# A change to a kernel

A Trainium2 kernel in raw Bass. Each change is traced through the code before it is run; then its result is given, and at the end why.

## The inputs

From the reference program:

~~~python
kernel_name = 'mk_gnn_resnorm_d2_gnn_r8_c6bc2f'
~~~

The reference program's inputs, by name, type and shape:

~~~text
x: float32 [6250, 128]
src: int32 [100000]
dst: int32 [100000]
edge_attr_32: float32 [100000, 32]
edge_weight1: float32 [100000, 1]
node_vec1: float32 [6250, 1]
L0_gnn_W: float32 [128, 128]
L0_gnn_b: float32 [128]
L1_gnn_w_src: float32 [128, 128]
L1_gnn_b_src: float32 [128]
L1_gnn_w_dst: float32 [128, 128]
L1_gnn_fc_w1: float32 [32, 64]
L1_gnn_fc_b1: float32 [64]
L1_gnn_fc_w2: float32 [64, 64]
L1_gnn_fc_b2: float32 [64]
L1_gnn_fc_w3: float32 [64, 128]
L1_gnn_fc_b3: float32 [128]
L1_gnn_w_sep: float32 [128, 256]
L1_gnn_b_sep: float32 [256]
L1_gnn_alpha_dot: float32 [1, 8, 16]
L1_gnn_w_proj: float32 [128, 128]
L1_gnn_b_proj: float32 [128]
~~~

## The kernel

This version passes the check below. Parts that the changes do not touch are left out, as marked.

~~~python
import numpy as np
from contextlib import ExitStack
N_NODES, N_EDGES, C = 6250, 100000, 128
P = 128
NB = (N_NODES + P - 1) // P
NP = NB * P
GE = 512
TPG = GE // P
NG = (N_EDGES + GE - 1) // GE
EP = NG * GE
NT = EP // P
NSB, GPS = 14, 14
# ... lines 13 to 15 left out
WIN = 64
HOLD, LAG = 16, 17
NW = NP + WIN
# ... lines 19 to 24 stand in the diff
DEG_STEPS = NT // DEG_T
HALF = NP // (NG // 2)
DP = NP * 8 // P
BIG = 1.0e30
LN_EPS = 1e-5
assert NSB * GPS == NG and NCH * CB == NB and DEG_STEPS * DEG_T == NT and HALF * (NG // 2) == NP and C % HALF == 0
assert (WB_ACT + WB_DVE + WB_POOL) * WB == NG and DP * P == NP * 8
def build(nc, a, out):
    import concourse.bass as bass
    from concourse import mybir
    f32, bf16, i32 = mybir.dt.float32, mybir.dt.bfloat16, mybir.dt.int32
    ALU, ACT, AX = mybir.AluOpType, mybir.ActivationFunctionType, mybir.AxisListType
    ds = bass.ds
# ... lines 38 to 43 stand in the diff
    sem = lambda name: top.enter_context(nc.semaphore(name))
    with top:
        acc = sbuf("acc", [P, 2, NW], f32)
        g_nodes = acc[:, 1, 0:NP].rearrange("p (b c) -> p b c", c=C)
        x1_nodes = sbuf("x1_nodes", [P, NB, C], f32)
        hold = sbuf("hold", [P, HOLD, GE], f32)
        gcn_acc = hold[:].rearrange("p a b -> p (a b)")[:, 0:NW]
        ratio8 = hold[:].rearrange("p a b -> p (a b)")
        src_i = sbuf("src_i", [P, NT + TPG], i32)
        dst_rel = sbuf("dst_rel", [P, NT + 2 * TPG], f32)
        win_i = sbuf("win_i", [P, NG + 2], i32)
        win_f = sbuf("win_f", [P, NG + 2], f32)
        last_f = sbuf("last_f", [P, NG], f32)
        win_iota = sbuf("win_iota", [P, NG + 2], f32)
        iota_i = sbuf("iota_i", [P, P], i32)
        iota_f = sbuf("iota_f", [P, P], f32)
# ... lines 60 to 65 left out
        slot_prev = sbuf("slot_prev", [P, 2, NG], f32)
        max_first = sbuf("max_first", [GPS * H, NSB], f32)
        max_last = sbuf("max_last", [GPS * H, NSB], f32)
        idx = sbuf("idx", [P, 4 * TPG], i32)
        gath = sbuf("gath", [P, 4, TPG, C], f32)
        onehot = sbuf("onehot", [P, 2, TPG, WIN], f32)
        mrad = sbuf("mrad", [P, 2, GE], f32)
        w_gcn = sbuf("w_gcn", [P, C], f32)
        w_sd = sbuf("w_sd", [P, 2 * C], f32)
        w1_bd = sbuf("w1_bd", [P, 2, P], f32)
        w2_bd = sbuf("w2_bd", [P, P], f32)
        w3_2 = sbuf("w3_2", [P, C], f32)
# ... lines 78 to 80 left out
        w_proj = sbuf("w_proj", [P, C], f32)
        b_gcn, b_src, b_proj = (sbuf(n, [P, C], f32) for n in ("b_gcn", "b_src", "b_proj"))
        b1_2, b2_2, b3, b_alpha, b_alpha_half, b_value = (sbuf(n, [P, 1], f32) for n in (
            "b1_2", "b2_2", "b3", "b_alpha", "b_alpha_half", "b_value"))
        neg_edge = sbuf("neg_edge", [GPS * H, GE + 1], f32)
        h_to_hv = sbuf("h_to_hv", [H, P], f32)
# ... lines 87 to 94 stand in the diff
            lo_b = sbuf("lo_b", [P, NT], bf16, st)
            iota_rep = sbuf("iota_rep", [P, P, DEG_T], bf16, st)
            hi_b = sbuf("hi_b", [P, NT], bf16, st)
            last_i = sbuf("last_i", [P, NG], i32, st)
            lo_hot = sbuf("lo_hot", [P, 2, P, DEG_T], bf16, st)
            hi_hot = sbuf("hi_hot", [P, 2, NB, DEG_T], bf16, st)
            xT = sbuf("xT", [P, CC], f32, st)
            attr = sbuf("attr", [P, 2, P], f32, st)
            ea_row = sbuf("ea_row", [P, 2, GE], f32, st)
            h1 = sbuf("h1", [P, 2 * P], f32, st)
            h2 = sbuf("h2", [P, 2 * P], f32, st)
        with ExitStack() as st:
            stage = sbuf("stage", [P, CC], f32, st)
# ... lines 108 to 110 left out
            std, rstd, shift = (sbuf(n, [P, CB], f32, st) for n in ("std", "rstd", "shift"))
            with ExitStack() as st3:
                xc = sbuf("xc", [P, CB, C], f32, st3)
                x1T = sbuf("x1T", [P, CC], f32, st3)
                ms_out = sbuf("ms_out", [P, 2, CB, C], f32, st3)
                md_rest = sbuf("md_rest", [P, CB, C], f32, st3)
                md_parts = sbuf("md_parts", [P, 2, CB, 3, C], bf16, st3)
            with ExitStack() as st5:
                scaled = sbuf("scaled", [P, CC], f32, st5)
                out_c = sbuf("out_c", [P, 2, CB, C], f32, st5)
                expand = sbuf("expand", [GPS * H, GPS, P], f32, st5)
                mrg = [sbuf(f"merge_{n}", [P, NG], f32, st5) for n in range(12)]
# ... lines 123 to 128 stand in the diff
            md_lz = sbuf("md_lz", [P, 2, C], bf16, st)
            hotT = sbuf("hotT", [P, 2, GE], bf16, st)
            msg = sbuf("msg", [P, 2, GE], f32, st)
            pre = sbuf("pre", [P, 2, GE], f32, st)
            tanh = sbuf("tanh", [P, 2, GE], f32, st)
            act_a = sbuf("act_a", [P, 2, GE], f32, st)
            wval = sbuf("wval", [P, 2, GE], f32, st)
            wts = sbuf("wts", [P, 2, TPG, H], f32, st)
            scores = sbuf("scores", [P, TPG, GPS * H], f32, st)
            seg_row = sbuf("seg_row", [GPS * H, GE], i32, st)
            fwd = sbuf("fwd", [GPS * H, GE], f32, st)
            seg_max = sbuf("seg_max", [GPS * H, GE], f32, st)
# ... lines 141 to 143 left out
        ps = top.enter_context(nc.psum_tensor("psum", [P, 8, 512], f32))
        psflat = ps[:].rearrange("p b n -> p (b n)")
        s_in = sem("s_inputs_loaded")
        s_const = sem("s_pool_constants")
        s_prep = sem("s_vector_prepared")
        s_xT = sem("s_xT_loaded")
        s_xw = sem("s_xw_product")
        s_xw_copied = sem("s_xw_copied")
        s_hot = sem("s_degree_onehots")
        s_in0, s_w0 = sem("s_dst_loaded"), sem("s_w_gcn_loaded")
        s_deg = sem("s_degree_products")
        s_sqrt, s_dis, s_g = sem("s_degree_sqrt"), sem("s_dis"), sem("s_g")
        s_gtab = sem("s_g_table_stored")
        s_idx = sem("s_indices_copied")
        s_g1 = [sem(f"s_pass1_rows_{j}") for j in range(4)]
        s_in1, s_ea = ([sem(f"s_{n}_{j}") for j in range(2)] for n in ("features_loaded", "edge_weights_loaded"))
        s_st1 = [sem(f"s_radial_stored_{j}") for j in range(2)]
        s_hot1, s_sum1, s_acc1 = sem("s_onehot1"), sem("s_sum1"), sem("s_acc1")
        s_l1, s_a1, s_l2, s_a2, s_l3, s_rad = (sem(n) for n in (
            "s_mlp1", "s_silu1", "s_mlp2", "s_silu2", "s_mlp3", "s_radial"))
        s_stage, s_t1, s_xin, s_x1, s_t2, s_x1T, s_mm, s_mso, s_mdo, s_mdp, s_x1c = (sem(n) for n in (
            "s_staged", "s_sums_turned", "s_x_chunk", "s_x1_chunk", "s_x1_turned", "s_x1T",
            "s_tables_product", "s_ms_ready", "s_md_ready", "s_md_parts", "s_x1_kept"))
        s_mst, s_mdt, s_padded = sem("s_ms_table_stored"), sem("s_md_table_stored"), sem("s_md_table_padded")
        s_zero = sem("s_acc_zeroed")
        s_ln1, s_ln2 = sem("s_ln_variance"), sem("s_ln_sqrt")
        s_g2 = [sem(f"s_pass2_rows_{j}") for j in range(2)]
        s_dst2, s_md2, s_rad2 = ([sem(f"s_{n}_loaded_{j}") for j in range(2)] for n in ("dst_row", "md_rows", "radial"))
        s_hotT, s_x, s_m, s_sepa, s_sepv, s_pre, s_held, s_u, s_sc = (sem(n) for n in (
            "s_hotT", "s_msg_sum", "s_msg", "s_alpha", "s_value", "s_pre", "s_held", "s_act", "s_scores"))
        s_v, s_agg, s_accd = sem("s_weighted"), sem("s_aggregated"), sem("s_accumulated")
        s_seg, s_sccopy, s_turn, s_shift, s_exp, s_back, s_p = (sem(n) for n in (
            "s_segment_rows", "s_scores_copied", "s_scores_turned", "s_shifted", "s_exp", "s_p_turned", "s_p"))
        s_mx, s_mxe, s_me, s_tot, s_wb = (sem(n) for n in (
# ... lines 178 to 183 stand in the diff
            "s_norm_steps", "s_ln_scales", "s_y_summed", "s_md_high_part", "s_md_middle_part", "s_md_rest", "s_weights_packed",
            "s_weights_inverted", "s_weights_unpacked", "s_weights_spread", "s_scaled", "s_totals_ready"))
        s_v_own, s_a_own, s_p_own = sem("s_vector_own"), sem("s_scalar_own"), sem("s_pool_own")
# ... lines 187 to 189 left out
        loads = [
            (src_i[:], a["srcE"]),
            (win_i[:], a["first"].partition_broadcast(P)), (last_i[:], a["last"].partition_broadcast(P)),
            (w_sd[:, 0:C], a["w_src"]), (w_sd[:, C:2 * C], a["w_dst"]),
# ... lines 194 to 206 left out
        def node_rows(tab, c):
            return tab[0:NP, :].rearrange("(b p) c -> p b c", p=P)[:, ds(c * CB, CB), :]
        def wait_past(eng, sem_, n):
            if not (isinstance(n, int) and n <= 0):
                eng.wait_ge(sem_, n)
        def write_back(eng, copy, first, end):
            with eng.Fori(first, end) as i:
# ... lines 214 to 219 stand in the diff
                    for j in range(2):
                        step(b, pair * 2 + j, pair, j, *parts)
            for k in range(4):
                step(0, k, k // 2, k % 2, True, k >= 1, k >= 2, False, None)
            pairs(0, 2, PPS, True, True, True, False, None)
            for k in range(6):
                step(1, k, k // 2, k % 2, True, True, True, k >= LAG - GPS, k if k < 4 else None)
            pairs(1, 3, PPS, True, True, True, True, None)
            with eng.Fori(2, NSB) as b:
# ... lines 229 to 236 left out
        def _(sp):
# ... lines 238 to 240 left out
            for dst, src in loads:
                sp.dma_start(dst, src).then_inc(s_in, 16)
            sp.wait_ge(s_const, 1)
            for dst, src in placed:
                sp.dma_start(dst, src).then_inc(s_in, 16)
# ... lines 246 to 249 left out
            sp.dma_start(g_tab.rearrange("(b p) c -> p b c", p=P), g_nodes).then_inc(s_gtab, 16)
            def load_attr(g, j):
                sp.dma_start(attr[:, j, :], a["attrT"][:, ds(g * P, P)]).then_inc(s_in1[j], 16)
            def load_ea(g, j):
                sp.dma_start(ea_row[:, j, :], a["ea_row"][:, ds(g * GE, GE)].partition_broadcast(P)).then_inc(s_ea[j], 16)
# ... lines 255 to 268 left out
            sp.dma_start(md_tab[NP:NW], zeros[:]).then_inc(s_padded, 16)
            def tables(c):
                sp.wait_ge(s_mso, c + 1)
                sp.sem_inc(s_store_seen, 1)
                wait_past(sp, s_mst, c * 16)
                sp.dma_start(node_rows(ms_tab, c), ms_out[:, ds(c % 2, 1)].rearrange("p o b c -> p (o b) c")).then_inc(s_mst, 16)
                sp.wait_ge(s_mdp, c + 1)
                sp.sem_inc(s_store_seen, 1)
                wait_past(sp, s_mdt, c * 16)
                sp.dma_start(md_tab[0:NP].rearrange("(b p) n c -> p b (n c)", p=P)[:, ds(c * CB, CB), :],
                             md_parts[:, ds(c % 2, 1)].rearrange("p o b n c -> p (o b) (n c)")).then_inc(s_mdt, 16)
            tables(0)
            with sp.Fori(1, NCH) as c:
                tables(c)
            sp.wait_ge(s_mst, 16 * NCH)
            sp.wait_ge(s_mdt, 16 * NCH)
# ... lines 285 to 290 stand in the diff
                w = sp.value_load(win_i[0:1, ds(g, 1)], min_val=0, max_val=NP - 1)
                sp.dma_start(md_hm[:, j, :], md_tab[ds(w, WIN), 0:2, :].rearrange("r n c -> n r c")).then_inc(s_md2[j], 16)
                sp.dma_start(md_lz[0:WIN, j, :], md_tab[ds(w, WIN), 2, :]).then_inc(s_md2[j], 16)
            def load_rad(g, j):
                sp.dma_start(mrad[:, j, :], rad_tab[ds(g, 1), :, :]).then_inc(s_rad2[j], 16)
            def next_loads(g, j):
                sp.wait_ge(s_hotT, g + 1)
                load_dst(g + 2, j)
                sp.wait_ge(s_x, g + 1)
# ... lines 300 to 302 left out
            def seg_load(b):
                rows = a["dst_row"][:, ds(b * (GPS * GE), GPS * GE)].rearrange("o (g e) -> g o e", g=GPS)
                sp.dma_start(seg_row[:], rows.broadcast_to([GPS, H, GE])).then_inc(s_seg, 16)
# ... lines 306 to 313 left out
            with sp.Fori(1, NSB - 1) as b:
# ... lines 315 to 319 left out
                with sp.Fori(2, PPS) as k:
                    for j in range(2):
                        next_loads(b * GPS + k * 2 + j, j)
            with sp.Fori(0, 2) as k:
# ... lines 324 to 327 left out
            with sp.Fori(2, PPS - 1) as k:
                for j in range(2):
                    next_loads(k * 2 + (j + (NSB - 1) * GPS), j)
# ... lines 331 to 336 stand in the diff
            sp.wait_ge(s_inv, 1)
            sp.dma_start(packed(acc[0:H, 1, 0:NP]), den_p[:, 1, :]).then_inc(s_unpacked, 16)
            sp.dma_start(packed(ratio8[0:H, 0:NP]), den_p[:, 2, :]).then_inc(s_unpacked, 16)
            def result(c):
                sp.wait_ge(s_y, c + 1)
                sp.sem_inc(s_store_seen, 1)
# ... lines 343 to 345 left out
            with sp.Fori(1, NCH) as c:
                result(c)
            sp.wait_ge(s_out, 16 * NCH)
        @block.gpsimd
        def _(pool):
# ... lines 351 to 361 left out
            nc.gpsimd.affine_select(out=hv_to_h[:], in_=hv_to_h[:], compare_op=ALU.not_equal, fill=1.0, base=0,
                                    pattern=[[-K, H]], channel_multiplier=1)
# ... lines 364 to 370 stand in the diff
                def arrived(i, m):
                    return i * (16 * TPG * 4 // R) + 16 * TPG * (m // R + 1)
                def step(i, first):
                    for n in range(4):
                        m = (n + 1) % 4
                        if not first or n == 3:
                            pool.wait_ge(sems[m % R], arrived(i if n == 3 else i - 1, m))
                            pool.sem_inc(s_slot, 1)
                        copy_list(i * 4 + (n + 1), m)
                        pool.wait_ge(s_idx, i * 4 + (n + 1 + copies_before))
                        pool.sem_inc(s_slot, 1)
# ... lines 382 to 391 stand in the diff
                    step(i, False)
# ... lines 393 to 398 stand in the diff
                nc.gpsimd.tensor_copy(x1_nodes[:, ds(c * CB, CB), :], xc[:]).then_inc(s_x1c, 1)
            def last_part(c):
                pool.wait_ge(s_mid, c + 1)
                pool.sem_inc(s_slot, 1)
                parts = lambda n: md_parts[:, ds(c % 2, 1), :, n].rearrange("p o b c -> p (o b) c")
                nc.gpsimd.tensor_tensor(md_rest[:], md_rest[:], parts(1), ALU.subtract).then_inc(s_part, 1)
                pool.wait_ge(s_part, c + 1)
                pool.sem_inc(s_slot, 1)
                nc.gpsimd.tensor_copy(parts(2), md_rest[:]).then_inc(s_mdp, 1)
            keep(0)
            with pool.Fori(1, NCH) as c:
                keep(c)
# ... lines 411 to 420 stand in the diff
            nc.gpsimd.affine_select(out=expand[:].rearrange("p g (h v) -> p g h v", h=H), in_=expand[:].rearrange("p g (h v) -> p g h v", h=H),
                                    compare_op=ALU.not_equal, fill=1.0, base=0,
# ... lines 423 to 425 left out
            nc.gpsimd.tensor_copy(marks[:, 2:3], marks[:, 3:4]).then_inc(s_wb, 1)
        @block.tensor
        def _(pe):
            mm = nc.tensor.matmul
# ... lines 430 to 462 left out
            def group1(i, n, first):
# ... lines 464 to 474 left out
                mm(ps[:, 2, 0:2 * P], w2_bd[:], h1[:], start=True, stop=True).then_inc(s_l2, 1)
                pe.wait_ge(s_hot1, g + 1)
                pe.wait_ge(s_g1[n], i * (16 * TPG) + 16 * TPG)
                if not start:
                    pe.wait_ge(s_acc1, g)
                for t in range(TPG):
                    last = mm(ps[:, 0, 0:WIN], gath[:, n, t, :], onehot[:, j, t, :], start=t == 0, stop=t == TPG - 1)
                last.then_inc(s_sum1, 1)
            for n in range(4):
                group1(0, n, True)
            with pe.Fori(1, NG // 4) as i:
# ... lines 486 to 491 stand in the diff
                for i in range(CB):
                    last = nc.tensor.transpose(psflat[:, i * P:i * P + P], stage[:, i * P:i * P + P], ident[:])
# ... lines 494 to 511 left out
            def x_of(g, q, j):
                pe.wait_ge(s_g2[j], q * (16 * TPG) + 16 * TPG)
# ... lines 514 to 519 left out
                last.then_inc(s_x, 1)
            def sep_of(g, j):
                pe.wait_ge(s_m, g + 1)
                wait_past(pe, s_pre, g)
                mm(ps[:, 2, :], w_alpha[:], msg[:, j, :], start=True, stop=True).then_inc(s_sepa, 1)
# ... lines 525 to 534 left out
            def agg_of(g, j):
                pe.wait_ge(s_v, g + 1)
                wait_past(pe, s_accd, g)
# ... lines 538 to 542 left out
                last.then_inc(s_agg, 1)
            def step4(b, k, pair, j, x, sep, sc, val, sm):
# ... lines 545 to 553 left out
                if val:
                    agg_of(g - LAG, 1 - j)
                if sm == 1:
                    pe.wait_ge(s_sccopy, b)
                    for t in range(TPG):
                        last = nc.tensor.transpose(ps[0:GPS * H, 6, t * P:t * P + P], scores[:, t, :], ident[:])
                    last.then_inc(s_turn, 1)
                if sm == 2:
                    pe.wait_ge(s_exp, b)
                    for t in range(TPG):
                        last = nc.tensor.transpose(ps[:, 6, t * GPS * H:(t + 1) * GPS * H], p_row[:, t * P:t * P + P], ident[0:GPS * H, 0:GPS * H])
# ... lines 565 to 576 stand in the diff
            pe.wait_ge(s_totals, 1)
            mm(ps[0:H, 3, 0:NG], hv_to_h[:], totals[:, 1, :], start=True, stop=True).then_inc(s_mx, 1)
            def spread(c):
                wait_past(pe, s_o, c)
                for n, (mat, src) in enumerate(((h_to_hv, acc[0:H, 1, :]), (bv_to_hv, ratio8[0:H, :]))):
                    for o in range(0, CC, 512):
                        w = min(512, CC - o)
                        last = mm(psflat[:, 1024 * n + o:1024 * n + o + w], mat[:], src[:, ds(c * CC + o, w)], start=True, stop=True)
                last.then_inc(s_spread, 1)
            def project(c):
                pe.wait_ge(s_o, c + 1)
                wait_past(pe, s_ysum, c + NCH)
# ... lines 589 to 600 left out
        def _(act):
# ... lines 602 to 606 left out
            af(dis[:], ps[:, 7, 0:NB], ACT.Sqrt, bias=1.0).then_inc(s_sqrt, 1)
            def group1(q, j, first):
# ... lines 609 to 612 left out
                af(h1[:], ps[:, 1, 0:2 * P], ACT.Silu, bias=b1_2[:]).then_inc(s_a1, 1)
# ... lines 614 to 616 left out
                af(h2[:], ps[:, 2, 0:2 * P], ACT.Silu, bias=b2_2[:]).then_inc(s_a2, 1)
            for j in range(2):
                group1(0, j, True)
            with act.Fori(1, NG // 2) as q:
                for j in range(2):
                    group1(q, j, False)
            def normalise(n, dst, sem_):
                act.wait_ge(s_ln1, n + 1)
                nc.scalar.sqrt(std[:], rstd[:]).then_inc(s_ln2, 1)
                act.wait_ge(s_ln3, n + 1)
# ... lines 627 to 633 stand in the diff
            def norm3b(c):
                wait_past(act, s_x1c, c)
                wait_past(act, s_t2, c)
# ... lines 637 to 641 left out
            def tables_parts(c, early):
                parts = lambda n: md_parts[:, ds(c % 2, 1), :, n].rearrange("p o b c -> p (o b) c")
                act.wait_ge(s_mm, c + 1)
                if not early:
                    act.wait_ge(s_mdt, (c - 1) * 16)
                nc.scalar.copy(parts(0), psflat[:, 3072:3072 + CC].rearrange("p (b c) -> p b c", c=C)).then_inc(s_hi, 1)
# ... lines 648 to 656 left out
            for c in (1, 2):
                chunk3(c, True)
            with act.Fori(3, NCH) as c:
# ... lines 660 to 666 stand in the diff
                sums = ps[:, 5, 0:2 * WIN].rearrange("p (a w) -> p a w", a=2)
                nc.scalar.copy(slot_prev[:, :, ds(g, 1)], acc[:, :, ds(w, 1)])
                nc.scalar.copy(slot_first[:, :, ds(g, 1)], sums[:, :, 0:1])
                nc.scalar.copy(acc[:, :, ds(w + 1, WIN - 1)], sums[:, :, 1:WIN]).then_inc(s_accd, 1)
            def step4(b, k, pair, j, x, sep, sc, val, sm):
                g = b * GPS + k
                if sep:
                    act.wait_ge(s_sepa, g)
                    wait_past(act, s_u, g - 2)
                    af(pre[:, 1 - j, :], ps[:, 2, :], ACT.Identity, bias=b_alpha[:])
                    af(tanh[:, 1 - j, :], ps[:, 2, :], ACT.Tanh, bias=b_alpha_half[:], scale=0.5).then_inc(s_pre, 1)
                    act.wait_ge(s_sepv, g)
                    if val:
                        act.wait_ge(s_v, g - (LAG - 1))
                    nc.scalar.copy(hold[:, ds((g - 1) % HOLD, 1), :], ps[:, 3, :]).then_inc(s_held, 1)
                if sm == 2:
# ... lines 683 to 690 stand in the diff
                act.wait_ge(s_mxe, n + 1)
                af(mrg[9 + n][:], mrg[9 + n][:], ACT.Exp).then_inc(s_me, 1)
            act.wait_ge(s_tot, 1)
            write_back(act, nc.scalar.copy, 0, WB_ACT)
            nc.scalar.copy(marks[:, 0:1], marks[:, 3:4]).then_inc(s_wb, 1)
            def norm5(c, early):
                if not early:
                    act.wait_ge(s_out, (c - 1) * 16)
                normalise(c + NCH, lambda i: out_c[:, ds(c % 2, 1), i, :], s_y)
            for c in range(2):
                norm5(c, True)
            with act.Fori(2, NCH) as c:
                norm5(c, False)
        @block.vector
        def _(dve):
            V = nc.vector
            tt, ts, stt = V.tensor_tensor, V.tensor_scalar, V.scalar_tensor_tensor
            own = [0]
            def chain(ins):
                own[0] += 1
                ins.then_inc(s_v_own, 1)
                dve.wait_ge(s_v_own, own[0])
# ... lines 713 to 720 left out
            def hots(s, j, first):
# ... lines 722 to 725 left out
                tt(hi_hot[:, j], iota_rep[:, 0:NB], tiles(hi_b, NB), ALU.is_equal).then_inc(s_hot, 1)
# ... lines 727 to 733 left out
            dve.wait_ge(s_xw_copied, NCH)
            tt(g_nodes, g_nodes, dis[:].unsqueeze(2).broadcast_to([P, NB, C]), ALU.mult).then_inc(s_g, 1)
            dve.wait_ge(s_in, N_IN)
            V.tensor_copy(part_f[:], part_i[:])
            V.tensor_copy(win_f[:], win_i[:])
            V.tensor_copy(last_f[:], last_i[:])
            V.memset(dst_rel[:, NT:], 0.0)
            V.tensor_copy(dst_rel[:, 0:NT], dst_i[:])
            ts(b_alpha_half[:], b_alpha[:], 0.5, None, ALU.mult)
            ts(a_dot[:], a_dot[:], 0.4, None, ALU.mult)
            tt(bv_to_hv[:], bv_to_hv[:], h_to_hv[:], ALU.mult)
            chain(V.memset(neg_edge[:], -BIG))
            chain(ts(part_w[0:WIN, :], part_f[0:WIN, :], 0.0, None, ALU.add))
            chain(ts(part_w[WIN:P, :], part_f[WIN:P, :], float(WIN), None, ALU.subtract))
# ... lines 748 to 754 stand in the diff
            def radial(g, q, j):
                dve.wait_ge(s_l3, g + 1)
                dve.wait_ge(s_ea[j], q * 16 + 16)
                wait_past(dve, s_st1[j], q * 16)
                halves = lambda z: z.rearrange("p (r e) -> p r e", r=2)
                stt(halves(mrad[:, j, :]), ps[:, 3:5, 0:2 * P], b3[:], halves(ea_row[:, j, :]), ALU.add, ALU.mult).then_inc(s_rad, 1)
            def group1(q, j, first):
# ... lines 762 to 764 left out
                w = dve.value_load(win_i[0:1, ds(g, 1)], min_val=0, max_val=NP - 1)
                wait_past(dve, s_acc1, g)
                prepare(q, j)
                dve.wait_ge(s_sum1, g + 1)
                window = gcn_acc[:, ds(w, WIN)]
                tt(window, window, ps[:, 0, 0:WIN], ALU.add).then_inc(s_acc1, 1)
# ... lines 771 to 775 left out
            def prepare(q, j):
                cols = lambda z, n: z[:, ds(n * HALF, HALF)]
                x1_flat = x1_nodes[:].rearrange("p b c -> p (b c)")
                if j == 0:
                    bias = b_gcn[:, ds(q % (C // HALF) * HALF, HALF)]
                    tt(cols(x1_flat, q), cols(x1_flat, q), bias, ALU.add)
                    if not (isinstance(q, int) and q == 0):
                        clear(q - 1)
                else:
                    stt(cols(x1_flat, q), cols(acc[:, 1, :], q), dis[:, ds(q // (C // HALF), 1)], cols(x1_flat, q), ALU.mult, ALU.add)
# ... lines 786 to 789 left out
            with dve.Fori(2, NG // 2) as q:
                for j in range(2):
                    group1(q, j, False)
# ... lines 793 to 798 stand in the diff
                    last = V.bn_stats(bn[:, i, :], y[:, i, :])
                last.then_inc(s_norm, 1)
                dve.wait_ge(s_norm, n * 4 + 2)
                dve.sem_inc(s_stats_seen, 1)
# ... lines 803 to 806 left out
                ts(rstd[:], mean_var[:, :, 1], LN_EPS, None, ALU.add).then_inc(s_ln1, 1)
# ... lines 808 to 812 left out
            def norm3(c):
# ... lines 814 to 820 left out
                V.tensor_copy(marks[:, 1:2], marks[:, 3:4]).then_inc(s_ysum, 1)
                statistics(c)
                scales(c)
            def tables3(c, early):
# ... lines 825 to 827 left out
                tt(ms_out[:, ds(c % 2, 1)].rearrange("p o b c -> p (o b) c"), psflat[:, 2048:2048 + CC].rearrange("p (b c) -> p b c", c=C),
                   b_src[:].unsqueeze(1).broadcast_to([P, CB, C]), ALU.add).then_inc(s_mso, 1)
                dve.wait_ge(s_hi, c + 1)
                wait_past(dve, s_mdp, c)
                tt(md_rest[:], psflat[:, 3072:3072 + CC].rearrange("p (b c) -> p b c", c=C),
                   md_parts[:, ds(c % 2, 1), :, 0].rearrange("p o b c -> p (o b) c"), ALU.subtract).then_inc(s_mdr, 1)
# ... lines 834 to 837 left out
            with dve.Fori(3, NCH) as c:
                norm3(c)
                tables3(c - 1, False)
            tables3(NCH - 1, False)
            dve.wait_ge(s_mso, NCH)
            dve.wait_ge(s_mdr, NCH)
# ... lines 844 to 856 stand in the diff
                tt(wval[:, j, :].rearrange("p (t h v) -> p t h v", t=TPG, h=H),
                   hold[:, ds(g % HOLD, 1), :].rearrange("p o (t h v) -> p (o t) h v", t=TPG, h=H), weights, ALU.mult).then_inc(s_v, 1)
            def maxima_of(b):
                dve.wait_ge(s_seg, b * 16 + 16)
                inner = neg_edge[:, 1:GE]
                tt(inner, seg_row[:, 1:GE], seg_row[:, 0:GE - 1], ALU.not_equal).then_inc(s_sm, 1)
                dve.wait_ge(s_sm, b * 4 + 1)
                ts(inner, inner, -BIG, None, ALU.mult).then_inc(s_sm, 1)
                dve.wait_ge(s_sm, b * 4 + 2)
                dve.wait_ge(s_turn, b + 1)
                turned = ps[0:GPS * H, 6, :]
                V.tensor_tensor_scan(fwd[:], neg_edge[:, 0:GE], turned, -BIG, ALU.add, ALU.max).then_inc(s_sm, 1)
                dve.wait_ge(s_sm, b * 4 + 3)
                V.tensor_tensor_scan(seg_max[:, ::-1], neg_edge[:, GE:0:-1], fwd[:, ::-1], -BIG, ALU.add, ALU.max).then_inc(s_sm, 1)
                dve.wait_ge(s_sm, b * 4 + 4)
                tt(shifted[:], turned, seg_max[:], ALU.subtract).then_inc(s_shift, 1)
                V.tensor_copy(max_first[:, ds(b, 1)], seg_max[:, 0:1])
                V.tensor_copy(max_last[:, ds(b, 1)], seg_max[:, GE - 1:GE]).then_inc(s_maxes, 1)
            def step4(b, k, pair, j, x, sep, sc, val, sm):
# ... lines 876 to 878 left out
                if sm == 3:
                    dve.wait_ge(s_back, b)
                    V.tensor_copy(p_edge[:].rearrange("p t g h -> p (t g h)"), ps[:, 6, 0:TPG * GPS * H]).then_inc(s_p, 1)
# ... lines 882 to 884 left out
                if x:
                    dve.wait_ge(s_x, g + 1)
                    dve.wait_ge(s_rad2[j], (b * PPS + pair) * 16 + 16)
                    tt(msg[:, j, :], ps[:, j, :], mrad[:, j, :], ALU.mult).then_inc(s_m, 1)
                    hotT_next(b, k, pair, j)
                if sep:
                    dve.wait_ge(s_pre, g)
                    wait_past(dve, s_sc, g - 2)
                    stt(act_a[:, 1 - j, :], tanh[:, 1 - j, :], 1.5, pre[:, 1 - j, :], ALU.add, ALU.mult).then_inc(s_u, 1)
                if sm == 1:
                    dve.wait_ge(s_sc, b * GPS)
                    V.tensor_copy(scores[:].rearrange("p t (g h) -> p g t h", g=GPS),
                                  ps[:, 4, 0:GPS * TPG * H].rearrange("p (g t h) -> p g t h", g=GPS, t=TPG)).then_inc(s_sccopy, 1)
            def hotT_next(b, k, pair, j):
                hotT_of(b * GPS + (k + 2), b * PPS + (pair + 1), j)
            for j in range(2):
                hotT_of(j, 0, j)
# ... lines 902 to 907 stand in the diff
            V.memset(cont, 0.0)
            V.memset(chained, 0.0)
            V.memset(m_lt, -BIG)
            V.memset(e_last, 0.0)
            chain(V.memset(e_chain, 0.0))
            V.tensor_copy(slot_first[:, 1, :], ps[:, 2, 0:NG])
            V.tensor_copy(slot_prev[:, 1, :], ps[:, 2, NG:2 * NG])
            V.tensor_copy(m_f.rearrange("p (b g) -> p g b", g=GPS), ps[:, 0, 0:NG].rearrange("p (g b) -> p g b", b=NSB))
            V.tensor_copy(m_l.rearrange("p (b g) -> p g b", g=GPS), ps[:, 1, 0:NG].rearrange("p (g b) -> p g b", b=NSB))
            tt(single, win_f[:, 0:NG], last_f[:], ALU.is_equal)
            chain(tt(cont[:, n1], win_f[:, n1], last_f[:, n0], ALU.is_equal))
            chain(tt(chained[:, n1], cont[:, n1], single[:, n0], ALU.mult))
# ... lines 920 to 926 left out
            tt(e_first, m_f, m_tot, ALU.subtract).then_inc(s_mxe, 1)
            chain(tt(e_last[:, n1], m_l[:, n0], m_tot[:, n1], ALU.subtract))
            ts(e_last, e_last, 0.0, None, ALU.min).then_inc(s_mxe, 1)
            chain(tt(e_chain[:, n1], m_tot[:, n0], m_tot[:, n1], ALU.subtract))
            ts(e_chain, e_chain, 0.0, None, ALU.min).then_inc(s_mxe, 1)
# ... lines 932 to 947 left out
            V.tensor_copy(totals[0:H, 1, :], ps[0:H, 3, 0:NG]).then_inc(s_tot, 1)
            dve.wait_ge(s_tot, 1)
            write_back(dve, V.tensor_copy, WB_ACT, WB_ACT + WB_DVE)
            V.tensor_copy(marks[:, 1:2], marks[:, 3:4]).then_inc(s_wb, 1)
# ... lines 952 to 954 left out
            tt(den_p[:, 2, :], den_p[:, 0, :], den_p[:, 1, :], ALU.mult).then_inc(s_inv, 1)
            def weigh5(c):
                dve.wait_ge(s_spread, c + 1)
                tt(scaled[:], psflat[:, 0:CC], acc[:, 0, ds(c * CC, CC)], ALU.mult).then_inc(s_scaled, 1)
            def add5(c):
                wait_past(dve, s_pr, c)
                dve.wait_ge(s_scaled, c + 1)
                tt(stage[:], psflat[:, 1024:1024 + CC], scaled[:], ALU.add).then_inc(s_o, 1)
            def norm5(c):
                dve.wait_ge(s_pr, c + 1)
                wait_past(dve, s_y, c)
                tt(y[:], psflat[:, 2048:2048 + CC].rearrange("p (b c) -> p b c", c=C), x1_nodes[:, ds(c * CB, CB), :], ALU.add).then_inc(s_norm, 1)
                dve.wait_ge(s_norm, c * 4 + (NCH * 4 + 1))
                V.tensor_copy(marks[:, 1:2], marks[:, 3:4]).then_inc(s_ysum, 1)
# ... lines 969 to 978 left out
def kernel(**inputs):
# ... lines 980 to 984 left out
    row = lambda x: np.ascontiguousarray(x.reshape(1, -1))
    pad = EP - N_EDGES
    src = np.concatenate([v["src"].astype(np.int32), np.zeros(pad, np.int32)])
    dst = np.concatenate([v["dst"].astype(np.int32), np.full(pad, NP - 1, np.int32)])
# ... lines 989 to 1015 left out
~~~

## The check

Each version is built for the chip and then run in the instruction-level simulator with its race detector on. The run must end, and the outputs must be finite and agree with the reference within bounds. A version can fail by a data race, a semaphore race, a deadlock, NaN or inf, wrong values, a read of memory that it has not written, or a refusal by the build. The simulator fills memory that was never written with NaN and refuses most reads of bytes that still belong to an earlier tile.

## Change 1, to the kernel above

~~~diff
--- before.py
+++ after.py
@@ -19,6 +19,7 @@
 CB = 7
 NCH = NB // CB
 CC = CB * P
+assert NW % WIN == 0
 H, K = 8, 16
 RAD, FC = 32, 64
 DEG_T = 14
@@ -38,6 +39,9 @@
     g_tab = nc.dram_tensor("g_tab", [NP, C], f32, kind="Internal").ap()
     ms_tab = nc.dram_tensor("ms_tab", [NP, C], f32, kind="Internal").ap()
     md_tab = nc.dram_tensor("md_tab", [NW, 3, C], bf16, kind="Internal").ap()
+    edge_rows = nc.dram_tensor("edge_rows", [EP, C], f32, kind="Internal").ap()
+    spill_wval = nc.dram_tensor("spill_wval", [NG, P, GE], f32, kind="Internal").ap()
+    spill_wts = nc.dram_tensor("spill_wts", [NG, P, TPG * H], f32, kind="Internal").ap()
     rad_tab = nc.dram_tensor("rad_tab", [NG, P, GE], f32, kind="Internal").ap()
     top = ExitStack()
     sbuf = lambda name, shape, dt, st=top: st.enter_context(nc.sbuf_tensor(name, shape, dt))
@@ -87,8 +91,13 @@
         bv_to_hv = sbuf("bv_to_hv", [H, P], f32)
         hv_to_h = sbuf("hv_to_h", [P, H], f32)
         ones_row = sbuf("ones_row", [1, P], f32)
-        marks = sbuf("marks", [P, 4], f32)
+        marks = sbuf("marks", [P, 8], f32)
         zeros = sbuf("zeros", [WIN, 3, C], bf16)
+        extra_i = sbuf("extra_i", [P, 3], i32)
+        ahead = sbuf("ahead", [P, 1], f32)
+        at_f, gap = sbuf("at_f", [P, 1], f32), sbuf("gap", [P, 1], f32)
+        at_i = sbuf("at_i", [P, 1], i32)
+        rel_w = sbuf("rel_w", [P, TPG], f32)
         with ExitStack() as st:
             dst_i = sbuf("dst_i", [P, NT], i32, st)
             lo_i, hi_i = (sbuf(n, [P, NT], i32, st) for n in ("lo_i", "hi_i"))
@@ -123,6 +132,11 @@
                 mrg2 = sbuf("mrg2", [P, 2, NG], f32, st5)
                 totals = sbuf("totals", [P, 2, NG], f32, st5)
                 den_p = sbuf("den_p", [P, 3, DP], f32, st5)
+        with ExitStack() as st:
+            far_f = sbuf("far_f", [P, 1], f32, st)
+            far_i = sbuf("far_i", [P, 1], i32, st)
+            far_md = sbuf("far_md", [P, 3, C], bf16, st)
+            far_row = sbuf("far_row", [P, C], f32, st)
         with ExitStack() as st:
             dst_row = sbuf("dst_row", [P, 2, GE], i32, st)
             md_hm = sbuf("md_hm", [P, 2, C], bf16, st)
@@ -178,6 +192,11 @@
             "s_max_product", "s_merge_shift", "s_merge_exp", "s_totals", "s_written_back"))
         s_o, s_pr, s_y, s_out = sem("s_o"), sem("s_projected"), sem("s_y_ready"), sem("s_out_stored")
         s_sm, s_maxes = sem("s_softmax_steps"), sem("s_group_maxima")
+        s_sum1_done, s_rows_ready, s_far_zero, s_fixed = (sem(n) for n in ("s_pass1_complete", "s_rows_ready", "s_md_table_cleared", "s_sums_complete"))
+        s_w1_free, s_w1_hot, s_w1_sum, s_w1_own, s_w1_rows, s_w1_idx = (sem(f"s_wide1_{n}") for n in ("free", "onehot", "sum", "own", "rows", "idx"))
+        s_far_own, s_far_dst, s_far_idx, s_far_rows, s_far_sum, s_far_st = (sem(f"s_far_{n}") for n in ("own", "dst", "idx", "rows", "sum", "stored"))
+        s_w2_free, s_w2_hot, s_w2_sum, s_w2_own, s_w2_rows, s_spill = (sem(f"s_wide2_{n}") for n in ("free", "onehot", "sum", "own", "rows", "spilled"))
+        s_spill_seen = sem("s_spill_seen")
         s_stats_seen, s_store_seen = sem("s_stats_seen"), sem("s_store_seen")
         s_slot, s_part = sem("s_slot_seen_free"), sem("s_part_steps")
         s_norm, s_ln3, s_ysum, s_hi, s_mid, s_mdr, s_packed, s_inv, s_unpacked, s_spread, s_scaled, s_totals = (sem(n) for n in (
@@ -214,6 +233,17 @@
                 at = [eng.value_load(win_i[0:1, ds(i * WB + n, 1)], min_val=0, max_val=NP - 1) for n in range(WB)]
                 for n in range(WB):
                     copy(acc[:, :, ds(at[n], 1)], totals[:, :, ds(i * WB + n, 1)])
+        def extra_windows(eng):
+            return eng.value_load(extra_i[0:1, 0:1], min_val=0, max_val=NP // WIN)
+        def any_wide(eng):
+            return eng.value_load(extra_i[0:1, 1:2], min_val=0, max_val=1)
+        def visits(eng, body, extra, after=None):
+            with eng.If(extra > 0):
+                with eng.Fori(0, extra) as k:
+                    with eng.Fori(0, NG) as g:
+                        body(k * NG + g, k, g)
+                    if after:
+                        after(k)
         def all_steps4(eng, step):
             def pairs(b, first, end, *parts):
                 with eng.Fori(first, end) as pair:
@@ -285,6 +315,18 @@
             sp.wait_ge(s_padded, 16)
             for j in range(2):
                 sp.wait_ge(s_st1[j], 16 * (NG // 2))
+            extra, wide = extra_windows(sp), any_wide(sp)
+            sp.sem_inc(s_far_st, 16)
+            with sp.If(wide > 0):
+                with sp.Fori(0, NT) as t:
+                    sp.wait_ge(s_far_sum, t + 1)
+                    sp.sem_inc(s_store_seen, 1)
+                    sp.dma_start(edge_rows[ds(t * P, P), :], far_row[:]).then_inc(s_far_st, 16)
+                sp.wait_ge(s_far_st, 16 * NT + 16)
+                with sp.Fori(0, NW // WIN) as n:
+                    sp.dma_start(md_tab[ds(n * WIN, WIN)], zeros[:]).then_inc(s_far_zero, 16)
+                sp.wait_ge(s_far_zero, 16 * (NW // WIN))
+            sp.sem_inc(s_rows_ready, 1)
             def load_dst(g, j):
                 sp.dma_start(dst_row[:, j, :], a["dst_row"][:, ds(g * GE, GE)].partition_broadcast(P)).then_inc(s_dst2[j], 16)
             def load_md(g, j):
@@ -331,6 +373,12 @@
             for j in range(2):
                 sp.wait_ge(s_hotT, NG - 1 + j)
                 load_dst(NG + j, j)
+            def load_spilled(n, k, g):
+                sp.wait_ge(s_w2_free, n + 1)
+                sp.sem_inc(s_store_seen, 1)
+                sp.dma_start(gath[:, 0].rearrange("p t c -> p (t c)"), spill_wval[ds(g, 1), :, :]).then_inc(s_w2_rows, 16)
+                sp.dma_start(gath[:, 1, 0, 0:TPG * H], spill_wts[ds(g, 1), :, :]).then_inc(s_w2_rows, 16)
+            visits(sp, load_spilled, extra)
             packed = lambda ap: ap.rearrange("h (i n) -> h i n", n=DP)
             sp.wait_ge(s_wb, 3)
             sp.dma_start(den_p[:, 0, :], packed(acc[0:H, 1, 0:NP])).then_inc(s_packed, 16)
@@ -364,7 +412,7 @@
             nc.gpsimd.memset(zeros[:], 0.0)
             nc.gpsimd.iota(iota_i[:], pattern=[[1, P]], base=0, channel_multiplier=0)
             nc.gpsimd.iota(part_i[:], pattern=[[0, 1]], base=0, channel_multiplier=1).then_inc(s_const, 1)
-            def gathers(tab, sems, used, copies_before):
+            def gathers(tab, sems, used, copies_before, narrow=None, wide=None):
                 R = len(sems)
                 def copy_list(g, n):
                     nc.gpsimd.tensor_copy(idx[:, n * TPG:(n + 1) * TPG], src_i[:, ds(g * TPG, TPG)]).then_inc(s_idx, 1)
@@ -382,10 +430,19 @@
                         if not (first and n < R):
                             pool.wait_ge(used, i * 4 + (n + 1 - R))
                             pool.sem_inc(s_slot, 1)
-                        for t in range(TPG):
-                            pool.indirect_dma_start(gath[:, n % R, t, :], None, tab,
-                                                    bass.IndirectOffsetOnAxis(idx[:, n * TPG + t:n * TPG + t + 1], 0)
-                                                    ).then_inc(sems[n % R], 16)
+                        def gather():
+                            for t in range(TPG):
+                                pool.indirect_dma_start(gath[:, n % R, t, :], None, tab,
+                                                        bass.IndirectOffsetOnAxis(idx[:, n * TPG + t:n * TPG + t + 1], 0)
+                                                        ).then_inc(sems[n % R], 16)
+                        if wide is None:
+                            gather()
+                            continue
+                        with pool.If(narrow > 0):
+                            gather()
+                        with pool.If(wide > 0):
+                            for t in range(TPG):
+                                pool.dma_start(gath[:, n % R, t, :], edge_rows[ds((i * 4 + n) * GE + t * P, P), :]).then_inc(sems[n % R], 16)
                 copy_list(0, 0)
                 step(0, True)
                 with pool.Fori(1, NG // 4) as i:
@@ -393,6 +450,21 @@
             pool.wait_ge(s_in, N_IN)
             pool.wait_ge(s_gtab, 16)
             gathers(g_tab, s_g1, s_sum1, 0)
+            for j in range(4):
+                pool.wait_ge(s_g1[j], 4 * TPG * NG)
+            pool.wait_ge(s_idx, NG + 1)
+            pool.wait_ge(s_prep, 1)
+            extra, wide = extra_windows(pool), any_wide(pool)
+            def gather_again(n, k, g):
+                pool.wait_ge(s_w1_free, n + 1)
+                pool.sem_inc(s_slot, 1)
+                nc.gpsimd.tensor_copy(idx[:, 0:TPG], src_i[:, ds(g * TPG, TPG)]).then_inc(s_w1_idx, 1)
+                pool.wait_ge(s_w1_idx, n + 1)
+                pool.sem_inc(s_slot, 1)
+                for t in range(TPG):
+                    pool.indirect_dma_start(gath[:, 0, t, :], None, g_tab, bass.IndirectOffsetOnAxis(idx[:, t:t + 1], 0)
+                                            ).then_inc(s_w1_rows, 16)
+            visits(pool, gather_again, extra)
             def keep(c):
                 pool.wait_ge(s_x1, c + 1)
                 pool.sem_inc(s_slot, 1)
@@ -411,10 +483,21 @@
                 last_part(c - 1)
             last_part(NCH - 1)
             pool.wait_ge(s_mst, 16 * NCH)
-            for j in range(4):
-                pool.wait_ge(s_g1[j], 4 * TPG * NG)
-            pool.wait_ge(s_idx, NG + 1)
-            gathers(ms_tab, s_g2, s_x, NG + 1)
+            pool.wait_ge(s_mdt, 16 * NCH)
+            pool.wait_ge(s_padded, 16)
+            with pool.If(wide > 0):
+                with pool.Fori(0, NT) as t:
+                    pool.wait_ge(s_far_dst, t + 1)
+                    pool.sem_inc(s_slot, 1)
+                    nc.gpsimd.tensor_copy(idx[:, 0:1], src_i[:, ds(t, 1)])
+                    nc.gpsimd.tensor_copy(idx[:, 1:2], far_i[:]).then_inc(s_far_idx, 1)
+                    pool.wait_ge(s_far_idx, t + 1)
+                    pool.sem_inc(s_slot, 1)
+                    for row, tab, n in ((gath[:, 0, 0, :], ms_tab, 0), (far_md[:].rearrange("p n c -> p (n c)"), md_tab.rearrange("r n c -> r (n c)"), 1)):
+                        pool.indirect_dma_start(row, None, tab, bass.IndirectOffsetOnAxis(idx[:, n:n + 1], 0)).then_inc(s_far_rows, 16)
+            pool.wait_ge(s_rows_ready, 1)
+            narrow = pool.value_load(extra_i[0:1, 2:3], min_val=0, max_val=1)
+            gathers(ms_tab, s_g2, s_x, NG + 1, narrow, wide)
             pool.wait_ge(s_accd, NG)
             nc.gpsimd.memset(expand[:], 0.0).then_inc(s_p_own, 1)
             pool.wait_ge(s_p_own, 2)
@@ -486,6 +569,15 @@
                 for n in range(4):
                     group1(i, n, False)
             l3(NG - 1)
+            pe.wait_ge(s_prep, 1)
+            extra = extra_windows(pe)
+            def sums_again(n, k, g):
+                pe.wait_ge(s_w1_rows, n * (16 * TPG) + 16 * TPG)
+                pe.wait_ge(s_w1_hot, n + 1)
+                for t in range(TPG):
+                    last = mm(ps[:, 0, 0:WIN], gath[:, 0, t, :], onehot[:, 0, t, :], start=t == 0, stop=t == TPG - 1)
+                last.then_inc(s_w1_sum, 1)
+            visits(pe, sums_again, extra)
             def turn_sums(c):
                 pe.wait_ge(s_stage, c + 1)
                 wait_past(pe, s_ysum, c)
@@ -565,12 +657,21 @@
                     last.then_inc(s_back, 1)
             pe.wait_ge(s_zero, 1)
             all_steps4(pe, step4)
+            def weighted_again(n, k, g):
+                pe.wait_ge(s_w2_rows, n * 32 + 32)
+                pe.wait_ge(s_w2_hot, n + 1)
+                for t in range(TPG):
+                    mm(ps[:, 5, 0:WIN], gath[:, 0, t, :], onehot[:, 0, t, :], start=t == 0, stop=t == TPG - 1)
+                for t in range(TPG):
+                    last = mm(ps[0:H, 5, WIN:2 * WIN], gath[:, 1, 0, t * H:t * H + H], onehot[:, 0, t, :], start=t == 0, stop=t == TPG - 1)
+                last.then_inc(s_w2_sum, 1)
+            visits(pe, weighted_again, extra)
             pe.wait_ge(s_const, 2)
             for n, src in enumerate((max_first, max_last)):
                 for g in range(GPS):
                     last = mm(ps[:, n, g * NSB:(g + 1) * NSB], expand[:, g, :], src[:], start=True, stop=True)
             last.then_inc(s_mx, 1)
-            pe.wait_ge(s_accd, NG)
+            pe.wait_ge(s_fixed, 1)
             for n, src in enumerate((slot_first, slot_prev)):
                 last = mm(ps[:, 2, n * NG:(n + 1) * NG], h_to_hv[:], src[0:H, 1, :], start=True, stop=True)
             last.then_inc(s_mx, 1)
@@ -627,7 +728,7 @@
                 for i in range(CB):
                     last = af(dst(i), y[:, i, :], ACT.Identity, bias=shift[:, i:i + 1], scale=rstd[:, i:i + 1])
                 last.then_inc(sem_, 1)
-            act.wait_ge(s_acc1, NG)
+            act.wait_ge(s_sum1_done, 1)
             def norm3(c):
                 wait_past(act, s_t1, c)
                 nc.scalar.copy(stage[:], gcn_acc[:, ds(c * CC, CC)]).then_inc(s_stage, 1)
@@ -660,7 +761,15 @@
                 chunk3(c, False)
             tables_x1T(NCH - 1)
             tables_parts(NCH - 1, False)
-            def accumulate(g):
+            act.wait_ge(s_prep, 1)
+            wide = any_wide(act)
+            def accumulate(g, j):
+                with act.If(wide > 0):
+                    act.wait_ge(s_v, g + 1)
+                    act.dma_start(spill_wval[ds(g, 1), :, :], wval[:, j, :]).then_inc(s_spill, 16)
+                    act.dma_start(spill_wts[ds(g, 1), :, :], wts[:, j].rearrange("p t h -> p (t h)")).then_inc(s_spill, 16)
+                    act.wait_ge(s_spill, g * 32 + 32)
+                    act.sem_inc(s_spill_seen, 1)
                 w = act.value_load(win_i[0:1, ds(g, 1)], min_val=0, max_val=NP - 1)
                 act.wait_ge(s_agg, g + 1)
                 wait_past(act, s_accd, g)
@@ -683,8 +792,7 @@
                     act.wait_ge(s_shift, b)
                     af(p_row[:], shifted[:], ACT.Exp).then_inc(s_exp, 1)
                 if val:
-                    accumulate(g - LAG)
-            act.wait_ge(s_prep, 1)
+                    accumulate(g - LAG, 1 - j)
             act.wait_ge(s_zero, 1)
             all_steps4(act, step4)
             for n in range(3):
@@ -748,7 +856,41 @@
             ts(win_iota[:], win_f[:], part_w[:], None, ALU.add)
             chain(tt(dst_rel[:, 0:NT].rearrange("p (g t) -> p g t", t=TPG), dst_rel[:, 0:NT].rearrange("p (g t) -> p g t", t=TPG),
                      win_f[:, 0:NG].unsqueeze(2).broadcast_to([P, NG, TPG]), ALU.subtract))
+            chain(tt(last_f[:], last_f[:], win_f[:, 0:NG], ALU.subtract))
+            chain(V.tensor_reduce(at_f[:], last_f[:], AX.X, ALU.max))
+            chain(V.tensor_copy(at_i[:], at_f[:]))
+            chain(ts(extra_i[:, 0:1], at_i[:], WIN.bit_length() - 1, None, ALU.arith_shift_right))
+            chain(ts(extra_i[:, 1:2], extra_i[:, 0:1], 1, None, ALU.min))
+            chain(ts(extra_i[:, 2:3], extra_i[:, 1:2], 0, None, ALU.is_equal))
+            chain(V.tensor_copy(last_f[:], last_i[:]))
             V.memset(gcn_acc, 0.0).then_inc(s_prep, 1)
+            dve.wait_ge(s_prep, 1)
+            extra, wide = extra_windows(dve), any_wide(dve)
+            def further_windows(free, hot, summed, steps, add, mark):
+                V.memset(ahead[:], float(WIN)).then_inc(steps, 1)
+                V.tensor_copy(marks[:, mark:mark + 1], marks[:, 3:4]).then_inc(free, 1)
+                def visit(n, k, g):
+                    done = n * 3 + k
+                    dve.wait_ge(free, n + 1)
+                    dve.sem_inc(s_stats_seen, 1)
+                    dve.wait_ge(steps, done + 1)
+                    dve.sem_inc(s_stats_seen, 1)
+                    ts(at_f[:], win_f[:, ds(g, 1)], ahead[:], float(NP), ALU.add, ALU.min).then_inc(steps, 1)
+                    dve.wait_ge(steps, done + 2)
+                    dve.sem_inc(s_stats_seen, 1)
+                    V.tensor_copy(at_i[:], at_f[:])
+                    tt(gap[:], win_f[:, ds(g, 1)], at_f[:], ALU.subtract).then_inc(steps, 1)
+                    dve.wait_ge(steps, done + 3)
+                    dve.sem_inc(s_stats_seen, 1)
+                    ts(rel_w[:], dst_rel[:, ds(g * TPG, TPG)], gap[:], None, ALU.add).then_inc(steps, 1)
+                    dve.wait_ge(steps, done + 4)
+                    dve.sem_inc(s_stats_seen, 1)
+                    tt(onehot[:, 0], iota_f[:, 0:WIN].unsqueeze(1).broadcast_to([P, TPG, WIN]),
+                       rel_w[:].unsqueeze(2).broadcast_to([P, TPG, WIN]), ALU.is_equal).then_inc(hot, 1)
+                    w = dve.value_load(at_i[0:1, 0:1], min_val=0, max_val=NP)
+                    dve.wait_ge(summed, n + 1)
+                    add(w).then_inc(free, 1)
+                visits(dve, visit, extra, lambda k: ts(ahead[:], ahead[:], float(WIN), None, ALU.add).then_inc(steps, 1))
             def make_onehot(g, j):
                 return tt(onehot[:, j], iota_f[:, 0:WIN].unsqueeze(1).broadcast_to([P, TPG, WIN]),
                           dst_rel[:, ds(g * TPG, TPG)].unsqueeze(2).broadcast_to([P, TPG, WIN]), ALU.is_equal)
@@ -793,6 +935,11 @@
             radial(NG - 1, NG // 2 - 1, 1)
             dve.wait_ge(s_acc1, NG)
             V.memset(acc[:, :, NP - HALF:NW], 0.0)
+            def add_window(w):
+                window = gcn_acc[:, ds(w, WIN)]
+                return tt(window, window, ps[:, 0, 0:WIN], ALU.add)
+            further_windows(s_w1_free, s_w1_hot, s_w1_sum, s_w1_own, add_window, 4)
+            V.tensor_copy(marks[:, 6:7], marks[:, 3:4]).then_inc(s_sum1_done, 1)
             def statistics(n):
                 dve.wait_ge(s_norm, n * 4 + 1)
                 for i in range(CB):
@@ -844,13 +991,31 @@
             V.memset(ps[:, 5, WIN:2 * WIN], 0.0).then_inc(s_zero, 1)
             dve.wait_ge(s_mdt, 16 * NCH)
             dve.wait_ge(s_mst, 16 * NCH)
+            with dve.If(wide > 0):
+                with dve.Fori(0, NT) as t:
+                    dve.wait_ge(s_far_st, t * 16 + 16)
+                    dve.sem_inc(s_stats_seen, 1)
+                    ts(far_f[:], dst_rel[:, ds(t, 1)], win_f[:, ds(t // TPG, 1)], None, ALU.add).then_inc(s_far_own, 1)
+                    dve.wait_ge(s_far_own, t * 3 + 1)
+                    dve.sem_inc(s_stats_seen, 1)
+                    V.tensor_copy(far_i[:], far_f[:]).then_inc(s_far_dst, 1)
+                    dve.wait_ge(s_far_rows, t * 32 + 32)
+                    dve.sem_inc(s_stats_seen, 1)
+                    tt(far_row[:], far_md[:, 0], far_md[:, 1], ALU.add).then_inc(s_far_own, 1)
+                    dve.wait_ge(s_far_own, t * 3 + 2)
+                    dve.sem_inc(s_stats_seen, 1)
+                    tt(far_row[:], far_row[:], far_md[:, 2], ALU.add).then_inc(s_far_own, 1)
+                    dve.wait_ge(s_far_own, t * 3 + 3)
+                    dve.sem_inc(s_stats_seen, 1)
+                    tt(far_row[:], far_row[:], gath[:, 0, 0, :], ALU.add).then_inc(s_far_sum, 1)
+            dve.wait_ge(s_rows_ready, 1)
             V.memset(md_lz[WIN:P], 0.0)
             def hotT_of(g, q, j):
                 dve.wait_ge(s_dst2[j], q * 16 + 16)
                 ts(hotT[:, j, :], dst_row[:, j, :], win_iota[:, ds(g, 1)], None, ALU.is_equal).then_inc(s_hotT, 1)
             def values_of(g, place, j):
                 dve.wait_ge(s_held, g + 1)
-                wait_past(dve, s_agg, g - 1)
+                wait_past(dve, s_accd, g - 1)
                 make_onehot(g, j)
                 weights = p_edge[:, :, ds(place, 1), :].rearrange("p t o h -> p t (o h)").unsqueeze(3).broadcast_to([P, TPG, H, K])
                 V.tensor_copy(wts[:, j], p_edge[:, :, ds(place, 1), :].rearrange("p t o h -> p t (o h)"))
@@ -902,6 +1067,17 @@
             all_steps4(dve, step4)
             cont, single, chained, fresh, m_f, m_l, m_tot, tmp, m_lt, e_first, e_last, e_chain = (m[:] for m in mrg)
             dve.wait_ge(s_accd, NG)
+            def add_windows(w):
+                window = acc[:, :, ds(w, WIN)]
+                return tt(window, window, ps[:, 5, 0:2 * WIN].rearrange("p (a w) -> p a w", a=2), ALU.add)
+            further_windows(s_w2_free, s_w2_hot, s_w2_sum, s_w2_own, add_windows, 5)
+            with dve.If(wide > 0):
+                dve.wait_ge(s_w2_free, extra * NG + 1)
+                dve.sem_inc(s_stats_seen, 1)
+                with dve.Fori(0, NG) as g:
+                    w = dve.value_load(win_i[0:1, ds(g, 1)], min_val=0, max_val=NP - 1)
+                    V.tensor_copy(slot_prev[:, :, ds(g, 1)], acc[:, :, ds(w, 1)])
+            V.tensor_copy(marks[:, 7:8], marks[:, 3:4]).then_inc(s_fixed, 1)
             dve.wait_ge(s_mx, 2)
             n1 = slice(1, NG)
             n0 = slice(0, NG - 1)
~~~

### Trace

1. Diff order, what each hunk touches.
   - An assert on NW and WIN.
   - DRAM tensors `edge_rows`, `spill_wval` and `spill_wts`.
   - `marks` grows to 8 columns. New small tiles: `extra_i`, `ahead`, `at_f`, `gap`, `at_i`, `rel_w`.
   - A scope holding `far_*`, and 23 semaphores.
   - Helpers `extra_windows`, `any_wide` and `visits`.
   - SP: an If block, then `sp.sem_inc(s_rows_ready, 1)`; later `load_spilled`.
   - Pool: `gathers` gets narrow and wide branches; the s_g1 and s_idx waits move earlier; `gather_again`; a far loop; a wait on s_rows_ready.
   - PE: `sums_again` (bank 0), `weighted_again` (bank 5), and s_fixed in place of s_accd.
   - ACT: s_sum1_done in place of s_acc1; a spill inside `accumulate`; the s_prep wait moves.
   - DVE: the extra_i chain, `further_windows` twice, a far loop, s_rows_ready, s_accd in place of s_agg in `values_of`, and s_fixed.

2. Constants. NB = 49, NP = 6272, NW = 6336 = 99 × 64, so the assert holds. GE = 512, NG = 196, EP = 100352, TPG = 4, NT = 784. The largest `edge_rows` start is 195·512 + 384, and adding 128 gives 100352, inside the tensor. `w` from at_i is at most 6272, and 6272 + 64 = 6336, inside `acc`.

3. Which branches run? `last_f - win_f` is the span of each group's destinations, its maximum goes to `at_f`, and `extra_i[:,0]` is that value shifted right by `WIN.bit_length() - 1` = 6. The unchanged kernel uses one 64-wide window per group and passes, so each real span must be below 64. In the last group 352 edges are padding at 6271. Its 160 real edges at about 16 per node start near 6240, a span of about 31. Hence extra = 0, wide = 0, narrow = 1. All `visits` bodies, the far loops and the spill are skipped; they still have to build.

4. Is the chain right? Each link is `chain(...)`, which waits on its own s_v_own count before the next, so each read sees a finished write. The shift works from an int32 tile to an int32 tile, the min gives 0, and `is_equal` 0 gives 1. `last_f` is then restored by `chain(V.tensor_copy(last_f[:], last_i[:]))`, which the later merge (`single`, `cont`) needs. The first read of last_f comes after earlier chains have drained the queue past its copy. Values here are below 2^24, hence exact.

5. Does every engine read extra_i after it is written? s_prep is incremented by the gcn_acc memset, issued after the last chain wait.
   - DVE, Pool, PE and ACT each have a `wait_ge(s_prep, 1)` before their value loads.
   - SP has none, but it passes `sp.wait_ge(s_st1[j], 16 * (NG // 2))`. Those stores carry mrad written by `radial` on DVE, later in DVE's program than the chain. The order is transitive and sufficient.
   - Pool's `narrow` load also sits behind s_prep.

6. SP narrow path: `sp.sem_inc(s_far_st, 16)`, the If skipped, then s_rows_ready = 1. Could Pool and DVE wait on it while SP waits on them? SP needs s_mst, s_mdt, s_padded and s_st1. DVE's new wait stands after its own mdt and mst waits, and Pool's after s_mst, s_mdt and s_padded. Everything SP needs is produced earlier in both programs, so no cycle exists.

7. Pool waits moved ahead of `keep(0)`. `copy_list` is called 1 + 4·49 = 197 = NG + 1 times, matching `s_idx, NG + 1`. Each s_g1[j] gets 49 groups × 4 × 16 = 3136 = 4·TPG·NG. PE's pass 1 consumes all of these without anything from `keep`, so the earlier position does not stall. The DMAs reading idx are complete before pass 2 rewrites it. In pass 2 the `narrow > 0` branch issues the same four gathers with the same 64 increments per group, and the wide branch adds none.

8. ACT's `act.wait_ge(s_sum1_done, 1)`: DVE passes `dve.wait_ge(s_acc1, NG)`, then memsets the acc tail, then `further_windows` writes `ahead` and `marks[:,4]`, then `marks[:,6]` increments s_sum1_done. No visit runs. gcn_acc is therefore final by way of s_acc1. The marks columns 4 to 7 are distinct from 0 to 3; their source, column 3, is the one earlier code already reads.

9. `values_of`: `wait_past(dve, s_accd, g - 1)` replaces s_agg. Is ordering lost? `accumulate(g-2)` waits `s_agg, g - 1` and then increments s_accd to g - 1, so the new wait implies the old one; the PE's reads of wval, wts and onehot slot g % 2 are finished.

   Could it deadlock? At step g DVE treats group G = g - 17 and needs ACT's accumulate of G - 2, issued at the end of ACT's step g - 2. That needs:
   - PE's agg at step g - 2;
   - `s_v, g - 18` for ACT's hold copy, which covers groups through g - 19 = G - 2 and which DVE made at step g - 2;
   - s_pre and s_sep chains on DVE work from g - 3 or so.

   First trip: G = 0 and 1 skip the wait or have n ≤ 0. G = 2 waits s_accd ≥ 1, from group 0 at ACT step 17, while DVE is in step 19. A middle trip has the same two-step slack. In the last trip, G = 195 waits for 194, group 193's accumulate, two steps earlier. The sm==2 wait on s_shift depends on DVE's maxima; its call site is not printed, but its inputs belong to that batch's early steps, so nothing printed points from step g - 2 to a later DVE step.

10. `accumulate(g - LAG, 1 - j)`: LAG is odd and GPS even, so slot parity is 1 - j, matching PE's `agg_of(g - LAG, 1 - j)`. With wide = 0, only the If test is added. `act.wait_ge(s_prep, 1)` simply moves earlier and s_prep already holds 1.

11. s_fixed. PE's slot_first and slot_prev matmuls wait for it. DVE reaches it after `dve.wait_ge(s_accd, NG)`, an empty visits, an empty If and the `marks[:,7]` copy, all before `dve.wait_ge(s_mx, 2)`. PE's first s_mx needs s_const 2 from Pool, which waits on s_accd and then on its own s_p_own. No cycle results, and ACT's slot writes are ordered through s_accd.

12. `ahead` is memset twice on DVE without a reader when extra = 0. Between them DVE passes many waits on its own later increments (s_norm, for instance), which come from instructions behind the first memset on a strict-FIFO engine. No conflict.

13. Legality of skipped code at build. Pool operands are SBUF only. `win_f[:, ds(t // TPG, 1)]` resembles `q // (C // HALF)` already used. `tt(window, window, ps...)` has one PSUM input. PE writes 64 columns of bank 5 in both groups. `tensor_reduce(..., AX.X, ALU.max)` has positional arguments whose order the printed lines do not confirm; AX was imported already, so an unseen use is plausible. Semaphores: roughly 135 in all, of the 256 on the core, of which some are reserved. Space: about 60 bytes are added at top level, and the far scope (about 1.3 KiB) shares the region of larger scopes.

14. Weighing. On the drawn data the new wide paths are dormant. The riskiest live change is the s_accd wait in `values_of`, closed by `accumulate`'s own `act.wait_ge(s_agg, g + 1)` and the two-step slack. The riskiest new read is SP's value load, closed by the s_st1 waits. What remains is the builder's acceptance of the many dynamic Ifs and loops, on which no printed line raises an objection. The forecast is a pass.

Verdict before the run: it passes the check (chance of passing: 79 in 100).

### Result

The version passed the check.

## Why change 1 passed

A near version failed with a data race:

~~~text
RaceCondition: Single-core race (core 0)
WRITE(marks) without proper synchronization with prior op WRITE(marks) which is DVE instruction #1027, but this WRITE is only synchronized with DVE instructions through #1022.
Prior Instruction I-5266 : DVE TensorCopy out=[dt.float32@marks_set+1:[[4, 128], [1, 1]]] in=[dt.float32@marks_set+3:[[4, 128], [1, 1]]]  update:S[s_wide1_free]++1
Current Instruction I-5341 : DVE TensorCopy out=[dt.float32@marks_set+1:[[4, 128], [1, 1]]] in=[dt.float32@marks_set+3:[[4, 128], [1, 1]]]  update:S[s_pass1_complete]++1
~~~

From that version to this one:

~~~diff
--- before.py
+++ after.py
@@ -92,5 +92,5 @@
         hv_to_h = sbuf("hv_to_h", [P, H], f32)
         ones_row = sbuf("ones_row", [1, P], f32)
-        marks = sbuf("marks", [P, 4], f32)
+        marks = sbuf("marks", [P, 8], f32)
         zeros = sbuf("zeros", [WIN, 3, C], bf16)
         extra_i = sbuf("extra_i", [P, 3], i32)
@@ -867,7 +867,7 @@
             dve.wait_ge(s_prep, 1)
             extra, wide = extra_windows(dve), any_wide(dve)
-            def further_windows(free, hot, summed, steps, add):
+            def further_windows(free, hot, summed, steps, add, mark):
                 V.memset(ahead[:], float(WIN)).then_inc(steps, 1)
-                V.tensor_copy(marks[:, 1:2], marks[:, 3:4]).then_inc(free, 1)
+                V.tensor_copy(marks[:, mark:mark + 1], marks[:, 3:4]).then_inc(free, 1)
                 def visit(n, k, g):
                     done = n * 3 + k
@@ -939,6 +939,6 @@
                 window = gcn_acc[:, ds(w, WIN)]
                 return tt(window, window, ps[:, 0, 0:WIN], ALU.add)
-            further_windows(s_w1_free, s_w1_hot, s_w1_sum, s_w1_own, add_window)
-            V.tensor_copy(marks[:, 1:2], marks[:, 3:4]).then_inc(s_sum1_done, 1)
+            further_windows(s_w1_free, s_w1_hot, s_w1_sum, s_w1_own, add_window, 4)
+            V.tensor_copy(marks[:, 6:7], marks[:, 3:4]).then_inc(s_sum1_done, 1)
             def statistics(n):
                 dve.wait_ge(s_norm, n * 4 + 1)
@@ -1071,5 +1071,5 @@
                 window = acc[:, :, ds(w, WIN)]
                 return tt(window, window, ps[:, 5, 0:2 * WIN].rearrange("p (a w) -> p a w", a=2), ALU.add)
-            further_windows(s_w2_free, s_w2_hot, s_w2_sum, s_w2_own, add_windows)
+            further_windows(s_w2_free, s_w2_hot, s_w2_sum, s_w2_own, add_windows, 5)
             with dve.If(wide > 0):
                 dve.wait_ge(s_w2_free, extra * NG + 1)
@@ -1078,5 +1078,5 @@
                     w = dve.value_load(win_i[0:1, ds(g, 1)], min_val=0, max_val=NP - 1)
                     V.tensor_copy(slot_prev[:, :, ds(g, 1)], acc[:, :, ds(w, 1)])
-            V.tensor_copy(marks[:, 1:2], marks[:, 3:4]).then_inc(s_fixed, 1)
+            V.tensor_copy(marks[:, 7:8], marks[:, 3:4]).then_inc(s_fixed, 1)
             dve.wait_ge(s_mx, 2)
             n1 = slice(1, NG)
~~~

The easiest place to break is the pair of DVE marker copies around an empty visit loop. `further_windows` writes a `marks` column with `.then_inc(free, 1)`. When `extra` is 0, the waits inside `visit` are skipped, including `dve.wait_ge(free, n + 1)`. The next marker copy, which increments `s_sum1_done`, then follows with no wait on the first.

Here the two copies write different bytes: `marks[:, mark:mark + 1]` with 4, and `marks[:, 6:7]`, in a tile widened to `[P, 8]`. Their common source, column 3, is only read.

In the near version both wrote `marks[:, 1:2]`. The message names exactly that pair: I-5266, which updates `s_wide1_free`, and I-5341, which updates `s_pass1_complete`. Both write `marks_set+1`. The later one was synchronised with DVE only through #1022, while the earlier write is #1027.

The deciding rule comes from the message: queue order on DVE does not count as ordering between two writes of the same bytes; a wait or an explicit drain is needed. Separate columns remove the overlap, so no wait is needed. A visit that ran would have waited on `free`, so the message likely reflects skipped visits.

On a chip. No chip run of this version is shown, and a pass in the simulator leaves that open.

The trace in hindsight. The forecast was right. Step 8 came nearest: it places the two copies in `marks[:,4]` and `marks[:,6]`, but the distinctness it states, "The marks columns 4 to 7 are distinct from 0 to 3", does not compare those two with each other. It did not say why distinctness matters, namely that no wait separates the two DVE copies when the visits are skipped, and step 14 named other places as the riskiest.

Step 3 rested on destinations that are not printed; the message's missing synchronisation fits `extra` = 0 and skipped visits. Step 5 rested on left-out store lines, step 9 on left-out step bodies and an "or so", and step 13 on an unconfirmed `tensor_reduce` argument order. The pass settles, for the simulator, step 13's build doubt and step 9's deadlock doubt. The wide branches stay not run, as step 3 infers.

To carry over. When a change adds DVE marker copies that exist only to raise a semaphore, check that two of them with no wait between write different bytes, tracing the path on which a conditional loop and its waits are skipped.
